# A change to a kernel

A Trainium2 kernel in raw Bass. Each change is traced through the code before it is run; then its result is given, and at the end why.

## The inputs

The reference program's inputs, by name, type and shape:

~~~text
x: float32 [32, 128, 128]
cond_256: float32 [32, 32]
L0_cond_Wq: float32 [128, 128]
L0_cond_Wk: float32 [128, 128]
L0_cond_Wv: float32 [128, 128]
L0_cond_Wo: float32 [128, 128]
L0_cond_g1w: float32 [128, 32]
L0_cond_g1b: float32 [128]
L0_cond_b1w: float32 [128, 32]
L0_cond_b1b: float32 [128]
L0_cond_g2w: float32 [128, 32]
L0_cond_g2b: float32 [128]
L0_cond_b2w: float32 [128, 32]
L0_cond_b2b: float32 [128]
L0_cond_gate_w: float32 [512, 128]
L0_cond_hid_w: float32 [512, 128]
L0_cond_out_w: float32 [128, 512]
~~~

## The kernel

This version passes the check below.

~~~python
from contextlib import ExitStack
import concourse.bass as bass
from concourse import mybir
ALU = mybir.AluOpType
ACT = mybir.ActivationFunctionType
AX = mybir.AxisListType
F32 = mybir.dt.float32
F32R = mybir.dt.float32r
BF16 = mybir.dt.bfloat16
EPS = 1e-6
def bass_cond_transformer_block(
    nc: bass.Bass,
    x: bass.AP,
    cond: bass.AP,
    mod_w: bass.AP,
    mod_b: bass.AP,
    attn_w: bass.AP,
    ffn_in_w: bass.AP,
    ffn_out_w: bass.AP,
    out: bass.AP,
):
    L, B, D = x.shape
    DT = cond.shape[0]
    H = 16
    DH = D // H
    HC = ffn_out_w.shape[1]
    NB = 4
    G = B // NB
    W = NB * L
    HQ = 4
    CH = H // HQ
    NK = NB * CH
    NP = 4
    VW = 32
    PARTS = 3
    Q_PART = [0, 0, 0, 1, 1, 2]
    K_PART = [0, 1, 2, 0, 1, 0]
    ROWS = DH * len(Q_PART)
    RAW_ROWS = 96
    SHIFT = RAW_ROWS
    STK = 16 * 2 * len(Q_PART)
    SCALE = float(DH) ** -0.5
    assert D == 128 and L == 128 and W == 512 and B % (2 * NB) == 0 and H * DH == D and HC == 4
    PV_LAG = 2
    RAW_LAG = 3
    OT, TR4, NORM, TRO, OTC, WO, X1 = 5, 7, 8, 9, 10, 10, 11
    XT2, XN2, HI2 = 14, 14, 15
    MS_SLOT, XT1, XN1 = -2, 0, 0
    HI1 = 5
    V_SLOT, VC_SLOT = 16, 18
    Q_SLOT, QHI, QREST, QMID, QLO = 15, 16, 17, 18, 20
    K_SLOT, KHI, KREST, KMID, KLO = 16, 17, 18, 19, 20
    CT_SLOT, SHIFT_SLOT = 19, 19
    FFN_SLOT = -2
    FFN_LATE = 5
    FIRST_SLOT, LAST_SLOT = -2, 20
    SLOTS = LAST_SLOT - FIRST_SLOT + 1
    HALF = NB // 2
    ctx = ExitStack()
    with ctx:
        def sb(name, shape, dt=F32):
            return ctx.enter_context(nc.sbuf_tensor(name, shape, dt))
        def bank(name):
            return ctx.enter_context(nc.psum_tensor(name, [128, 512], F32))
        def sem(name):
            return ctx.enter_context(nc.semaphore(name))
        cond_s = sb("cond_s", [DT, B])
        mod_w_s = sb("mod_w_s", [DT, 4, D])
        mod_b_s = sb("mod_b_s", [D, 4])
        attn_w_s = sb("attn_w_s", [D, 4, D])
        ffn_in_s = sb("ffn_in_s", [D, 2, HC * 128])
        ffn_out_s = sb("ffn_out_s", [128, HC, D])
        qk_hi = sb("qk_hi", [D, 2, D], F32R)
        qk_lo = sb("qk_lo", [D, 2, D], F32R)
        ffn_hi = sb("ffn_hi", [D, 2, HC * 128], F32R)
        ffn_lo = sb("ffn_lo", [D, 2, HC * 128], F32R)
        mod = sb("mod", [D, 4, B])
        ident = sb("ident", [128, 128])
        mhalf = sb("mhalf", [128, NB])
        ones = sb("ones", [H * NB, L], BF16)
        x_s = sb("x_s", [L, B * D])
        sqx = sb("sqx", [L, NB, D])
        sq1 = sb("sq1", [L, NB])
        ms1 = sb("ms1", [L, NB])
        inv1 = sb("inv1", [L, NB])
        xs1 = sb("xs1", [L, NB, D])
        xn1 = sb("xn1", [D, NB, L])
        xn1_hi = sb("xn1_hi", [D, W], F32R)
        xn1_lo = sb("xn1_lo", [D, W], F32R)
        qp = sb("qp", [D, PARTS, W], BF16)
        kp = sb("kp", [D, PARTS, W], BF16)
        q_rest = sb("q_rest", [D, W])
        k_rest = sb("k_rest", [D, W])
        qs = [sb(f"qs{u}", [128, H, W], BF16) for u in range(2)]
        ks = [sb(f"ks{u}", [128, H, W], BF16) for u in range(2)]
        va = [sb(f"va{u}", [L, NB, H, VW]) for u in range(2)]
        nmax = sb("nmax", [L, 128])
        shift = sb("shift", [H * NB, 2, L], BF16)
        p_s = sb("p_s", [L, NP, HQ * L])
        ot_s = sb("ot_s", [128, 2, CH * L])
        rden = sb("rden", [L, H])
        o_s = sb("o_s", [L, D])
        oT_s = sb("oT_s", [D, L])
        x1 = sb("x1", [L, NB, D])
        sqx1 = sb("sqx1", [L, NB, D])
        ms2 = sb("ms2", [L, NB])
        inv2 = sb("inv2", [L, NB])
        xs2 = sb("xs2", [L, NB, D])
        xn2 = sb("xn2", [D, NB, L])
        xn2_hi = sb("xn2_hi", [D, 2, NB, L], F32R)
        xn2_lo = sb("xn2_lo", [D, 2, NB, L], F32R)
        th = sb("th", [128, 2, W])
        gated = sb("gated", [128, W])
        hT = sb("hT", [128, 2, W])
        resid = sb("resid", [L, 2, NB, D])
        score = [bank("score0"), bank("score1")]
        gate_up = [bank("gate"), bank("up")]
        pv = [bank("pv0"), bank("pv1")]
        ffn_y = pv[1]
        tok = bank("tok")
        small = bank("small")
        def ffn_banks(ch):
            return score if ch == 1 else gate_up
        s_x = [sem("s_xin0"), sem("s_xin1")]
        s_xrest = sem("s_xrest")
        s_modw, s_attnw, s_ffnin, s_ffnout = sem("s_modw"), sem("s_attnw"), sem("s_ffnin"), sem("s_ffnout")
        s_stack = [sem("s_stack0"), sem("s_stack1")]
        s_shiftrow = [sem("s_shiftrow0"), sem("s_shiftrow1")]
        s_out = sem("s_out")
        s_ident0, s_ident, s_mhalf, s_va0, s_ones = (sem("s_ident0"), sem("s_ident"), sem("s_mhalf"), sem("s_va0"),
                                                     sem("s_ones"))
        s_onerows = sem("s_onerows")
        s_zeroq, s_zerok = [sem("s_zeroq0"), sem("s_zeroq1")], [sem("s_zerok0"), sem("s_zerok1")]
        s_modp, s_mod, s_whi, s_wlo = sem("s_modp"), sem("s_mod"), sem("s_whi"), sem("s_wlo")
        s_sq1 = sem("s_sq1")
        s_ms1, s_inv1, s_xs1, s_xt1, s_xn1, s_hi1, s_lo1 = (sem("s_ms1"), sem("s_inv1"), sem("s_xs1"), sem("s_xt1"),
                                                            sem("s_xn1"), sem("s_hi1"), sem("s_lo1"))
        s_v, s_va = sem("s_v"), sem("s_va")
        s_q, s_qhi, s_qrest, s_qmid, s_qlo = sem("s_q"), sem("s_qhi"), sem("s_qrest"), sem("s_qmid"), sem("s_qlo")
        s_k, s_khi, s_krest, s_kmid, s_klo = sem("s_k"), sem("s_khi"), sem("s_krest"), sem("s_kmid"), sem("s_klo")
        s_raw, s_max, s_maxT, s_shi, s_slo = sem("s_raw"), sem("s_max"), sem("s_maxT"), sem("s_shi"), sem("s_slo")
        s_score, s_exp, s_pv, s_ot, s_tr4, s_rden = (sem("s_score"), sem("s_exp"), sem("s_pv"), sem("s_ot"),
                                                     sem("s_tr4"), sem("s_rden"))
        s_o, s_oTp, s_oT, s_wo, s_x1 = sem("s_o"), sem("s_oTp"), sem("s_oT"), sem("s_wo"), sem("s_x1")
        s_ms2, s_inv2, s_xs2, s_xt2, s_xn2, s_hi2, s_lo2 = (sem("s_ms2"), sem("s_inv2"), sem("s_xs2"), sem("s_xt2"),
                                                            sem("s_xn2"), sem("s_hi2"), sem("s_lo2"))
        s_gate, s_up, s_tanh, s_gated, s_h, s_y, s_resid, s_fin = (
            sem("s_gate"), sem("s_up"), sem("s_tanh"), sem("s_gated"), sem("s_h"), sem("s_y"), sem("s_resid"),
            sem("s_fin"))
        def num(g):
            return g[0] * 2 + g[1]
        def plus(g, n):
            return (g[0] + (g[1] + n) // 2, (g[1] + n) % 2)
        def cols(g):
            return bass.ds(num(g) * W, W)
        def places(w):
            if isinstance(w[0], int):
                return {0: (HALF, NB), G: (0, HALF)}.get(num(w), (0, NB))
            return 0, NB
        def window_cols(w):
            p0, p1 = places(w)
            return bass.ds(num(w) * W + (p0 - HALF) * D, (p1 - p0) * D)
        def in_window(g, b):
            return (g[1] + (b >= HALF)) % 2, (b + HALF) % NB
        def run_steps(eng, step):
            last = (G // 2 - 1, 1)
            step(None, None, None, (0, 0))
            step(None, None, None, (0, 1))
            step(None, None, (0, 0), None)
            step(None, (0, 0), (0, 1), (1, 0))
            step((0, 0), (0, 1), (1, 0), (1, 1))
            with eng.Fori(1, G // 2 - 1) as i:
                for u in range(2):
                    step(plus((i, u), -1), (i, u), plus((i, u), 1), plus((i, u), 2))
            step(plus(last, -2), plus(last, -1), last, None)
            step(plus(last, -1), last, None, None)
            step(last, None, None, None, late=(G // 2, 0))
        def in_slot(p, c, s):
            return ([] if p is None else [(p, s + SLOTS)]) + ([] if c is None else [(c, s)])
        def windows(p, c, late):
            return ([(p, FFN_SLOT)] if p is not None else []) + (
                [(late, FFN_LATE)] if late is not None else [])
        block = ctx.enter_context(nc.Block())
        @block.sync
        def _(sp):
            def ahead(value):
                return value if isinstance(value, int) else sp.compute_val(value)
            def stack_rows(g, n, dst, parts, part_of, part, ready):
                sp.wait_ge(ready, n)
                for r in range(len(part_of)):
                    if part_of[r] == part:
                        sp.dma_start(dst[g[1]][DH * r:DH * r + DH, :, :].rearrange("d h w -> d (h w)"),
                                     parts[:, part, :]).then_inc(s_stack[g[1]], 16)
            def step(p, c, b, a, late=None):
                stores = []
                for w, _ in windows(p, c, late):
                    p0, p1 = places(w)
                    stores.append((ahead(num(w) * W + (p0 - HALF) * D), (p1 - p0) * D, ahead(num(w) + 1)))
                if c is not None:
                    scores_before, scores_done = ahead(NK * num(c)), ahead(NK * (num(c) + 1))
                if b is not None:
                    b_done = ahead(num(b) + 1)
                if a is not None:
                    a_done = ahead(num(a) + 1)
                for at, width, done in stores:
                    sp.wait_ge(s_fin, done)
                    sp.dma_start(out.rearrange("l b d -> l (b d)")[:, bass.ds(at, width)],
                                 x_s[:, bass.ds(at, width)]).then_inc(s_out, 16)
                if b is not None:
                    if c is not None:
                        sp.wait_ge(s_score, scores_before)
                    sp.wait_ge(s_shi, b_done)
                    sp.dma_start(qs[b[1]][SHIFT:SHIFT + 1, :, :].rearrange("d h w -> d (h w)"),
                                 shift[:, 0, :]).then_inc(s_shiftrow[b[1]], 16)
                    sp.wait_ge(s_slo, b_done)
                    sp.dma_start(qs[b[1]][SHIFT + 1:SHIFT + 2, :, :].rearrange("d h w -> d (h w)"),
                                 shift[:, 1, :]).then_inc(s_shiftrow[b[1]], 16)
                if a is not None:
                    if c is not None:
                        sp.wait_ge(s_score, scores_done)
                    else:
                        sp.wait_ge(s_zeroq[a[1]], 1)
                        sp.wait_ge(s_zerok[a[1]], 1)
                    stack_rows(a, a_done, qs, qp, Q_PART, 0, s_qhi)
                    stack_rows(a, a_done, qs, qp, Q_PART, 1, s_qmid)
                    stack_rows(a, a_done, ks, kp, K_PART, 0, s_khi)
                    stack_rows(a, a_done, ks, kp, K_PART, 1, s_kmid)
                    stack_rows(a, a_done, qs, qp, Q_PART, 2, s_qlo)
                    stack_rows(a, a_done, ks, kp, K_PART, 2, s_klo)
            x_cols = x.rearrange("l b d -> l (b d)")
            sp.dma_start(x_s[:, 0:W], x_cols[:, 0:W]).then_inc(s_x[0], 16)
            sp.dma_start(attn_w_s[:], attn_w).then_inc(s_attnw, 16)
            sp.dma_start(x_s[:, W:2 * W], x_cols[:, W:2 * W]).then_inc(s_x[1], 16)
            sp.dma_start(ffn_in_s[:], ffn_in_w).then_inc(s_ffnin, 16)
            sp.dma_start(ffn_out_s[:], ffn_out_w).then_inc(s_ffnout, 16)
            sp.dma_start(x_s[:, 2 * W:], x_cols[:, 2 * W:]).then_inc(s_xrest, 16)
            run_steps(sp, step)
            sp.wait_ge(s_out, 16 * (G + 1))
        @block.tensor
        def _(pe):
            def split_product(dst, w_hi, w_lo, v_hi, v_lo):
                pe.matmul(dst, w_hi, v_hi, start=True, stop=False)
                pe.matmul(dst, w_hi, v_lo, start=False, stop=False)
                return pe.matmul(dst, w_lo, v_hi, start=False, stop=True)
            def a_transpose(g, c, b):
                pe.wait_ge(s_xs1, num(g) + 1)
                pe.wait_ge(s_xn1, NB * num(g) + b)
                if c is not None and b == 0:
                    pe.wait_ge(s_x1, NB * num(c))
                if c is not None and b == 3:
                    pe.wait_ge(s_x1, NB * num(c) + 1)
                pe.transpose(small[:, 0:L], xs1[:, b, :], ident[:]).then_inc(s_xt1, 1)
            def a_values(g, c):
                pe.wait_ge(s_xn1, NB * (num(g) + 1))
                pe.wait_ge(s_va, num(g))
                if c is not None:
                    pe.wait_ge(s_ot, NB * num(c) + 3)
                for b in range(NB):
                    mm = pe.matmul(pv[0][:, b * L:(b + 1) * L], xn1[:, b, :], attn_w_s[:, 2, :], start=True, stop=True)
                mm.then_inc(s_v, 1)
            def a_query(g, c):
                if c is not None:
                    pe.wait_ge(s_exp, NK * (num(c) + 1) - 1)
                else:
                    pe.wait_ge(s_qrest, num(g))
                pe.wait_ge(s_lo1, 2 * (num(g) + 1))
                split_product(score[0][:], qk_hi[:, 0, :], qk_lo[:, 0, :], xn1_hi[:], xn1_lo[:]).then_inc(s_q, 1)
            def a_key(g, c):
                if c is not None:
                    pe.wait_ge(s_exp, NK * (num(c) + 1))
                else:
                    pe.wait_ge(s_krest, num(g))
                split_product(score[1][:], qk_hi[:, 1, :], qk_lo[:, 1, :], xn1_hi[:], xn1_lo[:]).then_inc(s_k, 1)
            def b_raw(g, p, k):
                b, ch = k // CH, k % CH
                if k == 0:
                    pe.wait_ge(s_stack[g[1]], STK * (g[0] + 1))
                    if p is not None:
                        pe.wait_ge(s_h, HC * (num(p) + 1))
                if k >= 2:
                    pe.wait_ge(s_max, NK * num(g) + k - 1)
                for j in range(HQ):
                    h = ch * HQ + j
                    mm = pe.matmul(gate_up[k % 2][:, j * L:(j + 1) * L], qs[g[1]][0:RAW_ROWS, h, b * L:(b + 1) * L],
                                   ks[g[1]][0:RAW_ROWS, h, b * L:(b + 1) * L], start=True, stop=True)
                mm.then_inc(s_raw, 1)
            def b_maxT(g, c):
                pe.wait_ge(s_max, NK * (num(g) + 1))
                pe.wait_ge(s_va, min(num(g) + 2, G) if isinstance(g[0], int) else num(g) + 2)
                if c is not None:
                    pe.wait_ge(s_ot, NB * num(c) + 3)
                pe.transpose(pv[0][:, 0:L], nmax[:], ident[:]).then_inc(s_maxT, 1)
            def c_scores(g, p, k):
                b, ch = k // CH, k % CH
                if k == 0:
                    pe.wait_ge(s_shiftrow[g[1]], 32 * (g[0] + 1))
                    pe.wait_ge(s_exp, NK * num(g))
                    ready = min(num(g) + 2, G) if isinstance(g[0], int) else num(g) + 2
                    pe.wait_ge(s_qrest, ready)
                    pe.wait_ge(s_krest, ready)
                    if p is not None:
                        pe.wait_ge(s_h, HC * num(p) + 2)
                if k >= 2:
                    pe.wait_ge(s_exp, NK * num(g) + k - 1)
                for j in range(HQ):
                    h = ch * HQ + j
                    mm = pe.matmul(score[k % 2][:, j * L:(j + 1) * L], ks[g[1]][:, h, b * L:(b + 1) * L],
                                   qs[g[1]][:, h, b * L:(b + 1) * L], start=True, stop=True)
                mm.then_inc(s_score, 1)
            def c_pv(g, p, k):
                b, ch = k // CH, k % CH
                if k == 0:
                    pe.wait_ge(s_va, num(g) + 1)
                    pe.wait_ge(s_slo, num(g) + 1)
                    pe.wait_ge(s_ot, NB * num(g))
                if k == CH and p is not None:
                    pe.wait_ge(s_fin, num(p) + 1)
                if ch == 0 and b >= 2:
                    pe.wait_ge(s_ot, NB * num(g) + b - 1)
                pe.wait_ge(s_exp, NK * num(g) + k + 1)
                for j in range(HQ):
                    h = ch * HQ + j
                    mm = pe.matmul(pv[b % 2][VW * j:VW * j + VW, ch * L:(ch + 1) * L], va[g[1]][:, b, h, :],
                                   p_s[:, k % NP, j * L:(j + 1) * L], start=True, stop=True)
                mm.then_inc(s_pv, 1)
            def c_tr4(g, b):
                pe.wait_ge(s_ot, NB * num(g) + b + 1)
                pe.wait_ge(s_o, NB * num(g) + b)
                pe.wait_ge(s_xn2, NB * num(g) + max(b - 1, 0))
                for ch in range(CH):
                    mm = pe.transpose(tok[:, ch * 128:(ch + 1) * 128], ot_s[:, b % 2, ch * L:(ch + 1) * L], ident[:])
                mm.then_inc(s_tr4, 1)
            def c_tro(g, b, a):
                pe.wait_ge(s_o, NB * num(g) + b + 1)
                pe.wait_ge(s_x1, NB * num(g) + b)
                if a is not None and b < 2:
                    pe.wait_ge(s_xn1, NB * num(a) + b + 3)
                pe.transpose(small[:, 0:L], o_s[:], ident[:]).then_inc(s_oTp, 1)
            def c_wo(g, b):
                pe.wait_ge(s_oT, NB * num(g) + b + 1)
                pe.matmul(small[:, L:2 * L], oT_s[:], attn_w_s[:, 3, :], start=True, stop=True).then_inc(s_wo, 1)
            def d_xt2(g, b):
                pe.wait_ge(s_xs2, NB * num(g) + b + 1)
                pe.wait_ge(s_o, NB * num(g) + min(b + 2, NB))
                pe.wait_ge(s_xn2, NB * num(g) + b)
                pe.transpose(tok[:, 0:L], xs2[:, b, :], ident[:]).then_inc(s_xt2, 1)
            def d_gate_up(w, c, ch):
                if ch == 0:
                    if isinstance(w[0], int):
                        pe.wait_ge(s_lo2, min(NB * num(w) + HALF, NB * G))
                        b_done = min(num(w) + 2, G)
                    else:
                        pe.wait_ge(s_lo2, NB * num(w) + HALF)
                        b_done = num(w) + 2
                    pe.wait_ge(s_max, NK * b_done)
                    pe.wait_ge(s_h, HC * num(w))
                elif ch == 1:
                    ready = min(num(w) + 3, G) if isinstance(w[0], int) else num(w) + 3
                    pe.wait_ge(s_qrest, ready)
                    pe.wait_ge(s_krest, ready)
                    pe.wait_ge(s_exp, min(NK * (num(w) + 1), NK * G) if isinstance(w[0], int) else NK * (num(w) + 1))
                    pe.wait_ge(s_h, HC * num(w))
                else:
                    before = {2: 0, 3: 2}[ch]
                    pe.wait_ge(s_gated, HC * num(w) + before + 1)
                p0, p1 = places(w)
                cs, ns = slice(ch * 128, ch * 128 + 128), slice(p0 * L, p1 * L)
                hi, lo = (x[:, w[1], p0:p1, :].rearrange("d b l -> d (b l)") for x in (xn2_hi, xn2_lo))
                gate, up = ffn_banks(ch)
                split_product(gate[:, ns], ffn_hi[:, 0, cs], ffn_lo[:, 0, cs], hi, lo).then_inc(s_gate, 1)
                if ch > 1:
                    pe.wait_ge(s_h, HC * num(w) + before + 1)
                split_product(up[:, ns], ffn_hi[:, 1, cs], ffn_lo[:, 1, cs], hi, lo).then_inc(s_up, 1)
            def d_out(w, ch):
                if ch == 0:
                    pe.wait_ge(s_ot, min(NB * (num(w) + 1), NB * G) if isinstance(w[0], int) else NB * (num(w) + 1))
                    pe.wait_ge(s_fin, num(w))
                pe.wait_ge(s_h, HC * num(w) + ch + 1)
                p0, p1 = places(w)
                for p in range(p0, p1):
                    mm = pe.matmul(ffn_y[:, p * D:(p + 1) * D], hT[:, ch % 2, p * L:(p + 1) * L], ffn_out_s[:, ch, :],
                                   start=(ch == 0 and p == p0), stop=(ch == HC - 1), skip_group_check=True)
                mm.then_inc(s_y, 1)
            def step(p, c, b, a, late=None):
                for s in range(FIRST_SLOT, LAST_SLOT + 1):
                    for w, first in windows(p, c, late):
                        if 0 <= s - first < HC:
                            d_gate_up(w, c, s - first)
                        if 0 <= s - first - 1 < HC:
                            d_out(w, s - first - 1)
                    if c is not None and 0 <= s < NK:
                        c_scores(c, p, s)
                    if c is not None and 0 <= s - PV_LAG < NK:
                        c_pv(c, p, s - PV_LAG)
                    if b is not None and 0 <= s - RAW_LAG < NK:
                        b_raw(b, p, s - RAW_LAG)
                    if a is not None and s in range(XT1, XT1 + 4 * NB, 4):
                        a_transpose(a, c, (s - XT1) // 4)
                    if a is not None and s == V_SLOT:
                        a_values(a, c)
                    for g, at in in_slot(p, c, s):
                        for n in range(NB):
                            if at == 4 * n + TR4:
                                c_tr4(g, n)
                            if at == 4 * n + TRO:
                                c_tro(g, n, a)
                            if at == 4 * n + WO:
                                c_wo(g, n)
                            if at == 4 * n + XT2:
                                d_xt2(g, n)
                    if b is not None and s == CT_SLOT:
                        b_maxT(b, c)
                    if a is not None and s == Q_SLOT:
                        a_query(a, c)
                    if a is not None and s == K_SLOT:
                        a_key(a, c)
            pe.wait_ge(s_modw, 48)
            for i in range(4):
                mm = pe.matmul(small[:, i * B:(i + 1) * B], mod_w_s[:, i, :], cond_s[:], start=True, stop=True)
            mm.then_inc(s_modp, 1)
            pe.wait_ge(s_mod, 4)
            pe.wait_ge(s_ident, 1)
            pe.wait_ge(s_attnw, 16)
            pe.wait_ge(s_ffnout, 16)
            pe.wait_ge(s_wlo, 2)
            pe.wait_ge(s_onerows, 64)
            run_steps(pe, step)
        @block.scalar
        def _(act):
            def a_norm(g, b):
                act.wait_ge(s_xt1, NB * num(g) + b + 1)
                if b == 0:
                    act.wait_ge(s_v, num(g))
                    act.wait_ge(s_lo1, 2 * num(g))
                act.activation(xn1[:, b, :], small[:, 0:L], ACT.Identity,
                               scale=mod[:, 0, bass.ds(num(g) * NB + b, 1)],
                               bias=mod[:, 1, bass.ds(num(g) * NB + b, 1)]).then_inc(s_xn1, 1)
            def a_values(g, c):
                act.wait_ge(s_v, num(g) + 1)
                if c is not None:
                    act.wait_ge(s_pv, NK * (num(c) + 1))
                act.activation(va[g[1]][:, :, :, 0:DH].rearrange("l b h d -> l (b h) d"),
                               pv[0][:].rearrange("l (n d) -> l n d", d=DH), ACT.Copy).then_inc(s_va, 1)
            def a_high(g, ready, src, dst, done):
                act.wait_ge(ready, num(g) + 1)
                before = plus(g, -1)
                if not (isinstance(g[0], int) and num(g) == 0):
                    act.wait_ge(s_stack[before[1]], STK * (before[0] + 1))
                act.activation(dst[:, 0, :], src[:], ACT.Copy).then_inc(done, 1)
            def a_middle(g, ready, rest, dst, done):
                act.wait_ge(ready, num(g) + 1)
                act.activation(dst[:, 1, :], rest[:], ACT.Copy).then_inc(done, 1)
            def c_exp(g, k):
                act.wait_ge(s_score, NK * num(g) + k + 1)
                if k == 0:
                    act.wait_ge(s_pv, NK * num(g))
                if k >= NP:
                    act.wait_ge(s_pv, NK * num(g) + k - NP + 1)
                act.activation(p_s[:, k % NP, :], score[k % 2][:], ACT.Exp, scale=SCALE).then_inc(s_exp, 1)
            def c_ot(g, b):
                act.wait_ge(s_pv, NK * num(g) + CH * (b + 1))
                if b >= 2:
                    act.wait_ge(s_tr4, NB * num(g) + b - 1)
                else:
                    act.wait_ge(s_tr4, NB * num(g))
                act.activation(ot_s[:, b % 2, :], pv[b % 2][:], ACT.Copy).then_inc(s_ot, 1)
            def c_oT(g, b):
                act.wait_ge(s_oTp, NB * num(g) + b + 1)
                act.wait_ge(s_wo, NB * num(g) + b)
                act.activation(oT_s[:], small[:, 0:L], ACT.Copy).then_inc(s_oT, 1)
            def d_norm(g, b):
                act.wait_ge(s_xt2, NB * num(g) + b + 1)
                act.wait_ge(s_lo2, NB * num(g))
                act.activation(xn2[:, b, :], tok[:, 0:L], ACT.Identity,
                               scale=mod[:, 2, bass.ds(num(g) * NB + b, 1)],
                               bias=mod[:, 3, bass.ds(num(g) * NB + b, 1)]).then_inc(s_xn2, 1)
            def d_tanh(w, ch):
                act.wait_ge(s_gate, HC * num(w) + ch + 1)
                if ch < 2:
                    act.wait_ge(s_gated, HC * num(w))
                else:
                    act.wait_ge(s_gated, HC * num(w) + ch - 1)
                ns = slice(places(w)[0] * L, places(w)[1] * L)
                act.activation(th[:, ch % 2, ns], ffn_banks(ch)[0][:, ns], ACT.Tanh, scale=0.5).then_inc(s_tanh, 1)
            def step(p, c, b, a, late=None):
                for s in range(FIRST_SLOT, LAST_SLOT + 1):
                    for w, first in windows(p, c, late):
                        if 0 <= s - first < HC:
                            d_tanh(w, s - first)
                    for g, at in in_slot(p, c, s):
                        for n in range(NB):
                            if at == 4 * n + OTC:
                                c_oT(g, n)
                    if c is not None and 0 <= s < NK:
                        c_exp(c, s)
                    for g, at in in_slot(p, c, s):
                        for n in range(NB):
                            if at == 4 * n + OT:
                                c_ot(g, n)
                            if at == 4 * n + XN2:
                                d_norm(g, n)
                    if a is not None and s in range(XN1, XN1 + 4 * NB, 4):
                        a_norm(a, (s - XN1) // 4)
                    if a is not None and s == VC_SLOT:
                        a_values(a, c)
                    if a is not None and s == QHI:
                        a_high(a, s_q, score[0], qp, s_qhi)
                    if a is not None and s == QMID:
                        a_middle(a, s_qrest, q_rest, qp, s_qmid)
                    if a is not None and s == KHI:
                        a_high(a, s_k, score[1], kp, s_khi)
                    if a is not None and s == KMID:
                        a_middle(a, s_krest, k_rest, kp, s_kmid)
            act.dma_start(mod_w_s[:], mod_w).then_inc(s_modw, 16)
            act.dma_start(cond_s[:], cond).then_inc(s_modw, 16)
            act.dma_start(mod_b_s[:], mod_b).then_inc(s_modw, 16)
            act.wait_ge(s_ones, 1)
            for u in range(2):
                act.wait_ge(s_zerok[u], 1)
                for row in (SHIFT, SHIFT + 1):
                    act.dma_start(ks[u][row:row + 1, :, :].rearrange("d h w -> d (h w)"), ones[:]).then_inc(s_onerows, 16)
            act.wait_ge(s_mod, 4)
            act.wait_ge(s_va0, 4)
            run_steps(act, step)
        @block.vector
        def _(dve):
            def a_mean(g, c):
                if c is None:
                    dve.wait_ge(s_x[g[1]], 16)
                else:
                    dve.wait_ge(s_xrest, 16)
                dve.wait_ge(s_ms1, num(g))
                for b in range(NB):
                    xb = x_s[:, bass.ds(num(g) * W + b * D, D)]
                    dve.scalar_tensor_tensor(out=sqx[:, b, :], in0=xb, scalar=1.0 / D, in1=xb, op0=ALU.mult, op1=ALU.mult,
                                             accum_out=sq1[:, b:b + 1]).then_inc(s_sq1, 1)
                dve.wait_ge(s_sq1, NB * (num(g) + 1))
                dve.tensor_scalar(ms1[:], sq1[:], EPS, None, ALU.add).then_inc(s_ms1, 1)
            def a_hi(g, n):
                dve.wait_ge(s_xn1, NB * num(g) + 2 * n + 2)
                if n == 0:
                    dve.wait_ge(s_k, num(g))
                    dve.wait_ge(s_lo1, 2 * num(g))
                dve.tensor_copy(xn1_hi[:, 2 * n * L:2 * (n + 1) * L],
                                xn1[:, 2 * n:2 * n + 2, :].rearrange("d b l -> d (b l)")).then_inc(s_hi1, 1)
            def a_rest(g, src, parts, rest, high, lowest, done):
                dve.wait_ge(high, num(g) + 1)
                dve.wait_ge(lowest, num(g))
                dve.tensor_tensor(rest[:], src[:], parts[:, 0, :], ALU.subtract).then_inc(done, 1)
            def b_max(g, k):
                b, ch = k // CH, k % CH
                dve.wait_ge(s_raw, NK * num(g) + k + 1)
                if k == 0:
                    dve.wait_ge(s_maxT, num(g))
                heads = nmax[:, ch * HQ * NB:(ch + 1) * HQ * NB].rearrange("l (j b) -> l j b", b=NB)
                dve.tensor_reduce(heads[:, :, b], gate_up[k % 2][:].rearrange("l (j m) -> l j m", j=HQ),
                                  AX.X, ALU.max, negate=True).then_inc(s_max, 1)
            def b_shift(g):
                dve.wait_ge(s_maxT, num(g) + 1)
                before = plus(g, -1)
                if not (isinstance(g[0], int) and num(g) == 0):
                    dve.wait_ge(s_shiftrow[before[1]], 32 * (before[0] + 1))
                dve.tensor_copy(shift[:, 0, :], pv[0][0:H * NB, 0:L]).then_inc(s_shi, 1)
                dve.wait_ge(s_shi, num(g) + 1)
                dve.tensor_tensor(shift[:, 1, :], pv[0][0:H * NB, 0:L], shift[:, 0, :],
                                  ALU.subtract).then_inc(s_slo, 1)
            def c_norm(g, b):
                dve.wait_ge(s_tr4, NB * num(g) + b + 1)
                heads = tok[:].rearrange("l (h v) -> l h v", v=VW)
                dve.reciprocal(rden[:], heads[:, :, DH]).then_inc(s_rden, 1)
                dve.wait_ge(s_rden, NB * num(g) + b + 1)
                dve.wait_ge(s_oTp, NB * num(g) + b)
                dve.tensor_tensor(o_s[:].rearrange("l (h d) -> l h d", h=H), heads[:, :, 0:DH],
                                  rden[:].unsqueeze(2).to_broadcast([L, H, DH]), ALU.mult).then_inc(s_o, 1)
            def c_x1(g, b):
                dve.wait_ge(s_wo, NB * num(g) + b + 1)
                if b == 0:
                    dve.wait_ge(s_resid, 2 * num(g))
                dve.tensor_tensor(x1[:, b, :], small[:, L:2 * L], x_s[:, bass.ds(num(g) * W + b * D, D)],
                                  ALU.add).then_inc(s_x1, 1)
                dve.wait_ge(s_x1, NB * num(g) + b + 1)
                dve.wait_ge(s_ms2, NB * num(g))
                dve.tensor_tensor_reduce(sqx1[:, b, :], x1[:, b, :], x1[:, b, :], 1.0 / D, EPS, ALU.mult, ALU.add,
                                         ms2[:, b:b + 1]).then_inc(s_ms2, 1)
            def d_hi(g, b):
                dve.wait_ge(s_xn2, NB * num(g) + b + 1)
                if b == HALF:
                    dve.wait_ge(s_up, HC * num(g))
                    dve.wait_ge(s_lo2, NB * num(g) + HALF)
                u, p = in_window(g, b)
                dve.tensor_copy(xn2_hi[:, u, p, :], xn2[:, b, :]).then_inc(s_hi2, 1)
            def d_hidden(w, ch):
                ns = slice(places(w)[0] * L, places(w)[1] * L)
                dve.wait_ge(s_tanh, HC * num(w) + ch + 1)
                dve.wait_ge(s_h, HC * num(w) + ch)
                dve.scalar_tensor_tensor(out=gated[:, ns], in0=th[:, ch % 2, ns], scalar=1.0, in1=ffn_banks(ch)[0][:, ns],
                                         op0=ALU.add, op1=ALU.mult).then_inc(s_gated, 1)
                dve.wait_ge(s_up, HC * num(w) + ch + 1)
                dve.wait_ge(s_gated, HC * num(w) + ch + 1)
                if ch < 2:
                    dve.wait_ge(s_y, HC * num(w))
                else:
                    dve.wait_ge(s_y, HC * num(w) + ch - 1)
                dve.scalar_tensor_tensor(out=hT[:, ch % 2, ns], in0=gated[:, ns], scalar=0.5, in1=ffn_banks(ch)[1][:, ns],
                                         op0=ALU.mult, op1=ALU.mult).then_inc(s_h, 1)
            def d_final(w):
                p0, p1 = places(w)
                dve.wait_ge(s_y, HC * (num(w) + 1))
                if isinstance(w[0], int) and num(w) == G:
                    dve.wait_ge(s_resid, 2 * G)
                else:
                    dve.wait_ge(s_resid, 2 * num(w) + 1)
                dve.tensor_tensor(x_s[:, window_cols(w)], ffn_y[:, p0 * D:p1 * D],
                                  resid[:, w[1], p0:p1, :].rearrange("l b d -> l (b d)"), ALU.add).then_inc(s_fin, 1)
            def step(p, c, b, a, late=None):
                for s in range(FIRST_SLOT, LAST_SLOT + 1):
                    if a is not None and s == MS_SLOT:
                        a_mean(a, c)
                    for w, first in windows(p, c, late):
                        if 0 <= s - first < HC:
                            d_hidden(w, s - first)
                        if s == first + HC:
                            d_final(w)
                    for g, at in in_slot(p, c, s):
                        for n in range(NB):
                            if at == 4 * n + NORM:
                                c_norm(g, n)
                            if at == 4 * n + X1:
                                c_x1(g, n)
                            if at == 4 * n + HI2:
                                d_hi(g, n)
                    if b is not None and 0 <= s - RAW_LAG < NK:
                        b_max(b, s - RAW_LAG)
                    if a is not None and s in (HI1, HI1 + 8):
                        a_hi(a, (s - HI1) // 8)
                    if b is not None and s == SHIFT_SLOT:
                        b_shift(b)
                    if a is not None and s == QREST:
                        a_rest(a, score[0], qp, q_rest, s_qhi, s_qlo, s_qrest)
                    if a is not None and s == KREST:
                        a_rest(a, score[1], kp, k_rest, s_khi, s_klo, s_krest)
            dve.memset(qs[0][:].bitcast(F32), 0.0).then_inc(s_zeroq[0], 1)
            dve.memset(ones[:], 1.0).then_inc(s_ones, 1)
            dve.wait_ge(s_modp, 1)
            dve.wait_ge(s_modw, 48)
            for i in range(4):
                dve.tensor_scalar(mod[:, i, :], small[:, i * B:(i + 1) * B], mod_b_s[:, i:i + 1], None,
                                  ALU.add).then_inc(s_mod, 1)
            dve.wait_ge(s_attnw, 16)
            dve.tensor_copy(qk_hi[:], attn_w_s[:, 0:2, :]).then_inc(s_whi, 1)
            dve.wait_ge(s_mhalf, 2)
            dve.wait_ge(s_ffnin, 16)
            dve.tensor_copy(ffn_hi[:], ffn_in_s[:]).then_inc(s_whi, 1)
            run_steps(dve, step)
        @block.gpsimd
        def _(pool):
            def a_inv(g):
                pool.wait_ge(s_ms1, num(g) + 1)
                pool.wait_ge(s_xs1, num(g))
                pool.tensor_tensor(inv1[:], ms1[:], mhalf[:], ALU.pow).then_inc(s_inv1, 1)
            def a_scale(g):
                pool.wait_ge(s_inv1, num(g) + 1)
                pool.wait_ge(s_xt1, NB * num(g))
                pool.tensor_tensor(xs1[:], x_s[:, cols(g)].rearrange("l (b d) -> l b d", b=NB),
                                   inv1[:].unsqueeze(2).to_broadcast([L, NB, D]), ALU.mult).then_inc(s_xs1, 1)
            def a_lo(g, n):
                pool.wait_ge(s_hi1, 2 * num(g) + n + 1)
                if n == 0:
                    pool.wait_ge(s_k, num(g))
                at = slice(2 * n * L, 2 * (n + 1) * L)
                pool.tensor_tensor(xn1_lo[:, at], xn1[:, 2 * n:2 * n + 2, :].rearrange("d b l -> d (b l)"),
                                   xn1_hi[:, at].bitcast(F32), ALU.subtract).then_inc(s_lo1, 1)
            def a_lowest(g, rest, parts, mid, done):
                pool.wait_ge(mid, num(g) + 1)
                before = plus(g, -1)
                if not (isinstance(g[0], int) and num(g) == 0):
                    pool.wait_ge(s_stack[before[1]], STK * (before[0] + 1))
                pool.tensor_tensor(parts[:, 2, :], rest[:], parts[:, 1, :], ALU.subtract).then_inc(done, 1)
            def d_inv(g, b):
                pool.wait_ge(s_ms2, NB * num(g) + b + 1)
                pool.wait_ge(s_xs2, NB * num(g))
                pool.tensor_tensor(inv2[:, b:b + 1], ms2[:, b:b + 1], mhalf[:, 0:1], ALU.pow).then_inc(s_inv2, 1)
            def d_scale(g, b):
                pool.wait_ge(s_inv2, NB * num(g) + b + 1)
                pool.wait_ge(s_xt2, NB * num(g))
                pool.tensor_tensor(xs2[:, b, :], x1[:, b, :], inv2[:, b:b + 1].to_broadcast([L, D]),
                                   ALU.mult).then_inc(s_xs2, 1)
            def d_lo(g, b):
                pool.wait_ge(s_hi2, NB * num(g) + b + 1)
                if b == HALF:
                    pool.wait_ge(s_up, HC * num(g))
                u, p = in_window(g, b)
                pool.tensor_tensor(xn2_lo[:, u, p, :], xn2[:, b, :], xn2_hi[:, u, p, :].bitcast(F32),
                                   ALU.subtract).then_inc(s_lo2, 1)
            def d_resid(g, b):
                pool.wait_ge(s_x1, NB * num(g) + b + HALF)
                if b == HALF:
                    pool.wait_ge(s_fin, num(g))
                u, p = in_window(g, b)
                pool.tensor_tensor(resid[:, u, p:p + HALF, :], x1[:, b:b + HALF, :],
                                   x_s[:, bass.ds(num(g) * W + b * D, HALF * D)].rearrange("l (b d) -> l b d", b=HALF),
                                   ALU.add).then_inc(s_resid, 1)
            def step(p, c, b, a, late=None):
                for s in range(FIRST_SLOT, LAST_SLOT + 1):
                    for g, at in in_slot(p, c, s):
                        for n in range(NB):
                            if at == 4 * n + X1:
                                d_inv(g, n)
                                d_scale(g, n)
                            if at == 4 * n + HI2:
                                d_lo(g, n)
                            if at == 4 * n + X1 + 2 and n % HALF == HALF - 1:
                                d_resid(g, n + 1 - HALF)
                    if a is not None and s == MS_SLOT:
                        a_inv(a)
                        a_scale(a)
                    if a is not None and s in (HI1, HI1 + 8):
                        a_lo(a, (s - HI1) // 8)
                    if a is not None and s == QLO:
                        a_lowest(a, q_rest, qp, s_qmid, s_qlo)
                    if a is not None and s == KLO:
                        a_lowest(a, k_rest, kp, s_kmid, s_klo)
            pool.memset(ident[:], 0.0).then_inc(s_ident0, 1)
            pool.memset(mhalf[:], -0.5).then_inc(s_mhalf, 1)
            pool.memset(nmax[:], 0.0).then_inc(s_mhalf, 1)
            pool.memset(ks[0][:].bitcast(F32), 0.0).then_inc(s_zerok[0], 1)
            pool.wait_ge(s_ident0, 1)
            pool.affine_select(out=ident[:], in_=ident[:], compare_op=ALU.not_equal, fill=1.0, base=0,
                               pattern=[[-1, 128]], channel_multiplier=1).then_inc(s_ident, 1)
            pool.memset(qs[1][:].bitcast(F32), 0.0).then_inc(s_zeroq[1], 1)
            pool.memset(ks[1][:].bitcast(F32), 0.0).then_inc(s_zerok[1], 1)
            pool.wait_ge(s_whi, 1)
            pool.tensor_tensor(qk_lo[:], attn_w_s[:, 0:2, :], qk_hi[:].bitcast(F32), ALU.subtract).then_inc(s_wlo, 1)
            for u in range(2):
                pool.memset(va[u][:], 0.0).then_inc(s_va0, 1)
                pool.wait_ge(s_va0, 2 * u + 1)
                pool.memset(va[u][:, :, :, DH:DH + 1], 1.0).then_inc(s_va0, 1)
            pool.wait_ge(s_whi, 2)
            pool.tensor_tensor(ffn_lo[:], ffn_in_s[:], ffn_hi[:].bitcast(F32), ALU.subtract).then_inc(s_wlo, 1)
            pool.wait_ge(s_mhalf, 2)
            run_steps(pool, step)
def kernel(x, cond_256, L0_cond_Wq, L0_cond_Wk, L0_cond_Wv, L0_cond_Wo, L0_cond_g1w, L0_cond_g1b, L0_cond_b1w,
           L0_cond_b1b, L0_cond_g2w, L0_cond_g2b, L0_cond_b2w, L0_cond_b2b, L0_cond_gate_w, L0_cond_hid_w,
           L0_cond_out_w):
    import numpy as np
    import concourse.bacc as bacc
    from concourse.bass_utils import run_bass_kernel_spmd
    heads, dim = 16, 128
    x, cond = np.asarray(x), np.asarray(cond_256)
    wq, wk, wv, wo = (np.asarray(w) for w in (L0_cond_Wq, L0_cond_Wk, L0_cond_Wv, L0_cond_Wo))
    def dim_head(w):
        return w.reshape(heads, dim // heads, dim).transpose(1, 0, 2).reshape(dim, dim)
    hid = np.asarray(L0_cond_gate_w).shape[0]
    arrays = {
        "x": x.transpose(1, 0, 2),
        "cond": cond.T,
        "mod_w": np.stack([np.asarray(w).T for w in (L0_cond_g1w, L0_cond_b1w, L0_cond_g2w, L0_cond_b2w)], axis=1),
        "mod_b": np.stack([np.asarray(b) for b in (L0_cond_g1b, L0_cond_b1b, L0_cond_g2b, L0_cond_b2b)], axis=1),
        "attn_w": np.stack([dim_head(wq).T, dim_head(wk).T, wv.T, wo.T], axis=1),
        "ffn_in_w": np.stack([np.asarray(L0_cond_gate_w).T, np.asarray(L0_cond_hid_w).T], axis=1),
        "ffn_out_w": np.asarray(L0_cond_out_w).T.reshape(hid // 128, 128, dim).transpose(1, 0, 2),
    }
    arrays = {f"in_{n}": np.ascontiguousarray(a) for n, a in arrays.items()}
    nc = bacc.Bacc("TRN2", target_bir_lowering=False, num_devices=1)
    aps = [nc.dram_tensor(n, a.shape, mybir.dt.from_np(a.dtype), kind="ExternalInput").ap() for n, a in arrays.items()]
    batch, length, _ = x.shape
    out = nc.dram_tensor("out_y", (length, batch, dim), F32, kind="ExternalOutput").ap()
    bass_cond_transformer_block(nc, *aps, out)
    r = run_bass_kernel_spmd(nc, [arrays], core_ids=[0])
    return np.ascontiguousarray(r.results[0]["out_y"].transpose(1, 0, 2))
~~~

## The check

Each version is built for the chip and then run in the instruction-level simulator with its race detector on. The run must end, and the outputs must be finite and agree with the reference within bounds. A version can fail by a data race, a semaphore race, a deadlock, NaN or inf, wrong values, a read of memory that it has not written, or a refusal by the build. The simulator fills memory that was never written with NaN and refuses most reads of bytes that still belong to an earlier tile. The race detector takes semaphore waits and drains, with what follows from them, as order. Queue order serves between TensorE's matmuls and transposes, except in the row-tile case below; on another engine it does not order a compute instruction's write after an earlier compute instruction's read, whatever the distance. It also counts as data races, when nothing orders them, two engines on one PSUM bank and 32-partition quadrant, reads included; two matmuls from different row tiles of one tiling mode into one bank and quadrant; and two Pool instructions in which different Q7 cores both read or both write the same 16 partitions, the cores being counted from each operand's start partition. A wait on an engine's compute instruction covers its earlier compute instructions. Most reads of SBUF or PSUM bytes last written under another tensor's name are refused, padding included.

## Change 1, to the kernel above

~~~diff
--- before.py
+++ after.py
@@ -47,9 +47,9 @@
     XT2, XN2, HI2 = 14, 14, 15
     MS_SLOT, XT1, XN1 = -2, 0, 0
     HI1 = 5
-    V_SLOT, VC_SLOT = 16, 18
-    Q_SLOT, QHI, QREST, QMID, QLO = 15, 16, 17, 18, 20
-    K_SLOT, KHI, KREST, KMID, KLO = 16, 17, 18, 19, 20
+    V_SLOT, VC_SLOT = 20, 20
+    Q_SLOT, QHI, QREST, QMID, QLO = 15, 16, 18, 19, 20
+    K_SLOT, KHI, KREST, KMID, KLO = 16, 18, 19, 20, 20
     CT_SLOT, SHIFT_SLOT = 19, 19
     FFN_SLOT = -2
     FFN_LATE = 5
@@ -250,11 +250,11 @@
                 if c is not None and b == 3:
                     pe.wait_ge(s_x1, NB * num(c) + 1)
                 pe.transpose(small[:, 0:L], xs1[:, b, :], ident[:]).then_inc(s_xt1, 1)
-            def a_values(g, c):
+            def a_values(g, b):
                 pe.wait_ge(s_xn1, NB * (num(g) + 1))
                 pe.wait_ge(s_va, num(g))
-                if c is not None:
-                    pe.wait_ge(s_ot, NB * num(c) + 3)
+                if b is not None:
+                    pe.wait_ge(s_slo, num(b) + 1)
                 for b in range(NB):
                     mm = pe.matmul(pv[0][:, b * L:(b + 1) * L], xn1[:, b, :], attn_w_s[:, 2, :], start=True, stop=True)
                 mm.then_inc(s_v, 1)
@@ -286,8 +286,9 @@
                 mm.then_inc(s_raw, 1)
             def b_maxT(g, c):
                 pe.wait_ge(s_max, NK * (num(g) + 1))
-                pe.wait_ge(s_va, min(num(g) + 2, G) if isinstance(g[0], int) else num(g) + 2)
-                if c is not None:
+                if c is None:
+                    pe.wait_ge(s_va, 2)
+                else:
                     pe.wait_ge(s_ot, NB * num(c) + 3)
                 pe.transpose(pv[0][:, 0:L], nmax[:], ident[:]).then_inc(s_maxT, 1)
             def c_scores(g, p, k):
@@ -310,7 +311,7 @@
             def c_pv(g, p, k):
                 b, ch = k // CH, k % CH
                 if k == 0:
-                    pe.wait_ge(s_va, num(g) + 1)
+                    pe.wait_ge(s_va, min(num(g) + 2, G) if isinstance(g[0], int) else num(g) + 2)
                     pe.wait_ge(s_slo, num(g) + 1)
                     pe.wait_ge(s_ot, NB * num(g))
                 if k == CH and p is not None:
@@ -386,18 +387,19 @@
                     for w, first in windows(p, c, late):
                         if 0 <= s - first < HC:
                             d_gate_up(w, c, s - first)
-                        if 0 <= s - first - 1 < HC:
-                            d_out(w, s - first - 1)
                     if c is not None and 0 <= s < NK:
                         c_scores(c, p, s)
                     if c is not None and 0 <= s - PV_LAG < NK:
                         c_pv(c, p, s - PV_LAG)
+                    for w, first in windows(p, c, late):
+                        if 0 <= s - first - 1 < HC:
+                            d_out(w, s - first - 1)
                     if b is not None and 0 <= s - RAW_LAG < NK:
                         b_raw(b, p, s - RAW_LAG)
                     if a is not None and s in range(XT1, XT1 + 4 * NB, 4):
                         a_transpose(a, c, (s - XT1) // 4)
                     if a is not None and s == V_SLOT:
-                        a_values(a, c)
+                        a_values(a, b)
                     for g, at in in_slot(p, c, s):
                         for n in range(NB):
                             if at == 4 * n + TR4:
@@ -616,11 +618,6 @@
                 for s in range(FIRST_SLOT, LAST_SLOT + 1):
                     if a is not None and s == MS_SLOT:
                         a_mean(a, c)
-                    for w, first in windows(p, c, late):
-                        if 0 <= s - first < HC:
-                            d_hidden(w, s - first)
-                        if s == first + HC:
-                            d_final(w)
                     for g, at in in_slot(p, c, s):
                         for n in range(NB):
                             if at == 4 * n + NORM:
@@ -629,6 +626,11 @@
                                 c_x1(g, n)
                             if at == 4 * n + HI2:
                                 d_hi(g, n)
+                    for w, first in windows(p, c, late):
+                        if 0 <= s - first < HC:
+                            d_hidden(w, s - first)
+                        if s == first + HC:
+                            d_final(w)
                     if b is not None and 0 <= s - RAW_LAG < NK:
                         b_max(b, s - RAW_LAG)
                     if a is not None and s in (HI1, HI1 + 8):
~~~

### Trace

1. The hunks in order.
 - Slots: V_SLOT 16→20, VC_SLOT 18→20, QMID 17→18 by name order (QREST 16→17 region: now Q_SLOT 15, QHI 16, QREST 18, QMID 19, QLO 20), and K_SLOT 16, KHI 18, KREST 19, KMID 20, KLO 20. These touch `pv[0]`, `xn1`, `va`, `score[0/1]`, `qp`, `kp`, `q_rest`, `k_rest`.
 - PE `a_values`: waits `s_slo >= num(b)+1` in place of `s_ot`. Touches `pv[0]`.
 - PE `b_maxT`: `s_va >= 2` only when c is None, else only `s_ot`. Touches `pv[0]`.
 - PE `c_pv`: `s_va` wait becomes num(g)+2, capped at G for static g.
 - PE `step`: `d_out` moves after `c_scores` and `c_pv`. Touches `pv[1]`, `hT`.
 - DVE `step`: `d_hidden` and `d_final` move after `c_norm`, `c_x1`, `d_hi`. Touches `gated`, `hT`, `x_s`, `o_s`, `x1`, `xn2_hi`.

2. Slot 20 on PE, steady step (p,c,b,a). In slot order: `c_pv` ended at slot 17, `b_raw` at 18, `b_maxT` at 19, `a_values` at 20. ACT `a_values` at 20, DVE `b_shift` at 19. So the `pv[0]` chain is c's pv for place 2, ACT c_ot(c,2), maxT(b), b_shift (s_slo), values(a), ACT va copy, then the next step's c_pv.

3. Is `pv[0]` free when `b_maxT` writes? c_ot(c,2) sits at slot 4·2+5=13 and gives s_ot = 4·num(c)+3, which the wait names. The former values copy: values of group b were made in the previous step, and their ACT copy must precede. Next step's c_pv(k=0) waits s_va ≥ num(c)+2 = num(b)+1, covering values(b), and precedes b_maxT in PE order. PE waits block the queue, so the copy is done. Closed when c is not None.

4. With c None and b present: step(None,None,(0,0),None) has b=(0,0), a=None; s_va≥2 is needed. Values of (0,0) and (0,1) come from steps 1 and 2. At step 3 b_maxT waits s_va ≥ 2, met by ACT's earlier steps. Steps with c present begin at step(None,(0,0),(0,1),(1,0)), c=(0,0): wait s_va ≥ 2, met. Closed.

5. `a_values` in steps 1 and 2 (b None): waits s_xn1≥4 and s_va≥num(g). Step 1 num 0, step 2 num 1: s_va≥1 from step 1's ACT copy. Order with later: step 4 a=(1,0), num 2: s_va≥2 and s_slo≥num(0,1)+1=2. b_shift(0,1) runs on DVE at slot 19 of that step, after maxT(0,1) at PE slot 19. No cycle: maxT needs s_max for b, raw ended at slot 18. Closed.

6. Does dropping `s_ot` in `a_values` leave pv[0] exposed to ACT's read? s_slo(b) follows s_maxT(b), which followed s_ot = 4num(c)+3 on PE. PE itself waited that. Place 3 of c uses pv[1]. Closed. ACT `a_values` still waits s_pv ≥ NK(num(c)+1); c_pv ended at slot 17, earlier on PE, so it is met.

7. c_pv k=0 wait for dynamic g: num(g)+2 where in the loop c=(i,u), b=num+1, a=num+2. s_va at entry: values through num(c)+1 are made in the previous step (its a = num(c)+1), so count = num(c)+2. Exactly met. Static: step 4 c=(0,0) needs 2; step 5 c=(0,1) needs 3, values(1,0) made in step 4. Last ones: c=plus(last,-1), num G-2: min(G,G)=G, values(last) made in the last loop trip, i=G/2-2, u=1, a = plus(·,2) = (G/2-1,1)=last. Met. last: capped at G. Closed.

8. ACT order at slot 20 with the new places: ACT slot order: c_oT, c_exp, c_ot, d_norm, a_norm, a_values(20), a_high Q(16), a_middle Q(19), a_high K(18), a_middle K(20). In slot 20: `a_values` precedes `a_middle` K. ACT `a_values` waits s_v, whose PE matmul waits s_slo(b), from DVE slot 19. DVE slot 19: c_x1(c,2), d_hi(c,1), b_max none, b_shift, then a_rest K (KREST 19). b_shift needs maxT at PE slot 19, needing s_max for all k; DVE b_max through slot 18. DVE slot 18 a_rest Q waits s_qhi from ACT slot 16, needing s_q. Could s_q be delayed? PE a_query is slot 15, waits s_exp≥NK(num(c)+1)-1: exp k=14 at ACT slot 14. And s_lo1. Fine. DVE slot 19 waits s_khi from ACT 18, needing s_k from PE slot 16, waiting s_exp 16 at ACT slot 15. Closed.

9. PE order at slot 20: `a_values` comes before `in_slot` items. PE slots 19 b_maxT is late in slot 19. Are there items before it that need later ones? in_slot for c at slots up to 20: c_tr4(c,3) at 19; it waits s_ot≥4num(c)+4 (ACT c_ot at 17), s_o ≥ 4num(c)+3 (DVE c_norm(c,2) at 16) and s_xn2 ≥ 4num(c)+2. d_norm(c,1) is ACT slot 18, from d_xt2(c,1) at PE 18, from s_xs2 at Pool slot 15 and s_o≥4num+3. Closed. d_xt2(c,0) at slot 14 waits s_o≥2 (DVE c_norm(c,1) at 12). Fine.
 ACT at slot 18: d_norm(c,1) then KHI. Was KHI's slot 17; the score[1] evacuation is later only. Does anything on DVE need KHI earlier? DVE slot 18: d_hi(c,0) at slot 15, d_hi(c,1) at 19 needs ACT 18. Closed.

10. Pool: QLO 20, KLO 20 unchanged, but in one slot: Q's then K's. s_qmid from ACT 19, s_kmid from ACT 20 after a_values. Pool slot 19's d_lo(c,1) waits DVE. X1+2 slot 13+4n=17 for d_resid. Nothing later-slot on ACT waits Pool in slot 20. Closed. SP's order waits qhi, qmid, khi, kmid, qlo, klo: all produced without SP in this step? a_high waits s_stack of the previous group, issued in SP's previous step. SP also waits s_score scores_done first. Closed.

11. Next-step users of score banks: c_scores waits s_qrest and s_krest, DVE slots 18 and 19; with a=num(c)+2 the next c needs num(c)+3. Formula num(g)+2 with g the next c equals a's count+1. Closed. `q_rest` rewrite waits s_qlo ≥ num(g); `qp[:,1]` rewrite in a_middle follows a_high's s_stack wait in the same ACT queue. Closed.

12. `d_out` after `c_pv`. FFN window at FFN_SLOT -2: d_gate_up slots -2..1, d_out slots -1..2 for p. d_final at DVE slot 2. pv[1] = ffn_y; c_pv places with b%2=1 begin at k=4, slot 6, waiting s_fin≥num(p)+1. c_pv(k=0) at slot 2 now precedes d_out(3) at slot 2. c_pv(0) waits s_va, s_slo, s_ot≥4num(c), s_exp k=0. Does any need d_out(3) first? s_ot≥4num(c) is ACT c_ot(p,3), in in_slot (p, s+23): slot 17 of the c step, so no carry. s_slo(c) previous step. c_scores(0) slot 0 waits s_h≥4num(p)+2; DVE d_hidden(1) at slot -1. c_scores(2) at slot 2 waits s_exp k=1, ACT slot 1: c_exp(0) at 0, d_tanh(3) at slot 1 precedes. d_tanh(3) waits s_gate ch 3, PE slot 1. Closed.
 c_scores(1) at slot 1 comes before d_out(2); d_out(ch) needs s_h ch+1. d_gate_up(2) at slot 0 waits s_gated ch 0, and up waits s_h 1. d_gate_up(3) waits s_gated 3, s_h 3. DVE d_hidden(2) needs s_y ≥ 4num(w)+1, d_out(0), PE slot -1. d_hidden(3) at slot 1 needs s_y+2: d_out(1) at PE slot 0, after c_scores(0). c_scores(0) waits s_exp(prev), s_h 2: no need of d_out(1). Closed.

13. DVE: `d_hidden` now follows p's carried tail. Carried items (p at s+23): slots -2..: at=21..; NORM 9+4·3=21 → slot -2 c_norm(p,3); X1 n=3 at 23 → slot 0; HI2 n=2 at 23 → slot 0, n=3 at 27 → slot 4. Window p in slots -2..1 previously came before them in the same slot. DVE slot -2 now: c_norm(p,3), then d_hidden(0). c_norm(p,3) waits s_tr4 ≥ 4num(p)+4, from PE c_tr4(p,3) at at=19, previous step. s_oTp≥4num(p)+3: c_tro(p,2) at at=17. Closed.
 Slot 0: c_x1(p,3) waits s_wo n=3 at at=22 → PE slot -1, in `in_slot`, after d_gate_up(1), d_out(0) in that PE slot. PE slot -1 d_out(0) waits s_h≥1: DVE d_hidden(0) at slot -2, and s_ot ≥4(num(p)+1). Closed. c_wo(p,3) waits s_oT from ACT slot -1 after d_tanh(1), needing s_gate 2. c_tro(p,3) at 21 → PE slot -2.
 d_hi(p,2) slot 0 waits s_xn2 n=2 at ACT at 22 → slot -1, from d_xt2(p,2) PE slot -1, needing s_o≥4, s_xs2 n=2 (Pool 19), s_xn2≥2. As b==HALF it waits s_up ≥ 4num(p), all of the previous window, and s_lo2≥4num+2. Closed.
 DVE slot 0 delaying d_hidden(2): PE slot 0 needs d_gate_up(2): s_gated 1, s_h 1, from DVE slot -2. PE slot 0 c_scores waits s_h 2, DVE slot -1. None needs DVE slot 0. Closed.

14. Slot -1 in DVE: at=22, nothing for DVE. Late window at FFN_LATE 5..8, d_out 6..9: final step p=last, c None; c_x1(p,3) slot 0, d_hi(p,3) slot 4, before slot 5. `late` d_gate_up waits s_lo2 all, Pool slot 4. Closed.
 d_final(p) at slot 2 waits s_y 4: PE slot 2 d_out(3) after c_scores(2) and c_pv(0). Its DVE neighbour in slot 2: none carried (at 25). c_pv(0) needs s_exp(0). Closed; c_tr4 needs s_ot later. b_max slot 3 on.
 `d_resid` second pair at at=25 → Pool slot 2 waits s_x1≥4num+4 and s_fin ≥ num(p); d_final(p) waits 2num+1 only. Closed.

15. Races from the moves: `gated`/`hT`/`x_s` accesses carry their own waits. c_x1(p,3) reads x_s of group p's place 3; d_final(p) in window p writes cols num·W-256..+256, i.e. places 0,1 of p. c_x1(p,0/1) and a_mean reads of those columns precede: s_resid≥2num+1 followed s_x1≥2 of p, which covers DVE's reads. The pool's a_scale read of those columns was seen through s_xs1 to s_x1 chain. Unchanged by the diff.
 d_gate_up(w,ch=1) writes score banks in slot -1 and waits s_qrest, s_krest num(w)+3 = through group a of the previous step. ch 0 writes gate_up, waits s_max b_done. Unchanged.

16. PV with s_va in `va` reuse: ACT a_values(a) writes va[a%2], same buffer as c; waits s_pv ≥ NK(num(c)+1). Closed. xn1 reuse: a_norm b==0 waits s_v ≥ num(g); PE a_transpose in the next step at slot 0 needs s_xn1; ACT slot 0 needs s_v from PE slot 20 of the previous step. Closed. small/shift: maxT(b) next waits? pv[0] read by b_shift ordered before values by s_slo; then values' copy before the next c_pv by s_va. In steps with a None, b present: step(..., c, last, None): b_shift then the next c_pv waits s_slo≥num(c)+1 = the count of that b. Step 3 (b only) the same. PE c_pv in the G-loop waits s_slo≥num(c)+1, met.
 PSUM bank: values on partitions 0–127 while DVE reads pv[0] 0–63: ordered by s_slo, since s_slo's instruction also reads it last.

17. Semaphore monotony: no increment changed; each wait names one producer. Weighing: the riskiest new access is PE's `b_maxT` write to `pv[0]` without the `s_va` wait, closed by `pe.wait_ge(s_va, ... num(g) + 2)` in `c_pv` earlier on the same queue. No cycle was found in the reordered slots. The forecast is a pass.

Verdict before the run: it passes the check (chance of passing: 85 in 100).

### Result

The version passed the check.

## Why change 1 passed

A near version failed with a data race:

~~~text
PsumBankConflict: PSUM bank conflict (core 0): PE WRITE(pv0) and the earlier Activation READ(pv0) both use PSUM bank 4, partitions 0-31, and nothing orders them: the earlier instruction is Activation instruction #24 and engine PE is only synchronized with Activation instructions through #22.
Prior Instruction I-3008 : ACT Activation wait:S[s_v]>=2 out=[dt.float32@va1_set:[[2048, 128], [32, 64], [1, 8]]] in=[dt.float32@pv0_set:[[512, 128], [1, 512]], 0, 1, 0] func=ActivationFunctionType.Copy  update:S[s_va]++1
[cut]
~~~

From that version to this one:

~~~diff
--- before.py
+++ after.py
@@ -287,6 +287,7 @@
             def b_maxT(g, c):
                 pe.wait_ge(s_max, NK * (num(g) + 1))
-                pe.wait_ge(s_va, num(g) + 1)
-                if c is not None:
+                if c is None:
+                    pe.wait_ge(s_va, 2)
+                else:
                     pe.wait_ge(s_ot, NB * num(c) + 3)
                 pe.transpose(pv[0][:, 0:L], nmax[:], ident[:]).then_inc(s_maxT, 1)
~~~

The easiest place to break is the third startup call, `step(None, None, (0, 0), None)`. It has no `c`, so no `c_pv` comes before `b_maxT` on the PE queue. The transpose into `pv[0][:, 0:L]` is PE's next write of `pv[0]` after the value matmuls of groups (0,0) and (0,1). Activation copies each result out of `pv[0]`, and the second copy raises `s_va` to 2. The added line `pe.wait_ge(s_va, 2)` makes PE wait for that copy.

The near version had `pe.wait_ge(s_va, num(g) + 1)`. For g = (0,0) that is 1, which the first copy already meets. Its message names the second: I-3008 waits `S[s_v]>=2`, writes `va1`, reads `pv0`, and PE WRITE(pv0) is unordered after it. The PE instruction is cut from the message, but the only wait that the repair adds stands before this transpose.

When `c` is present, `c_pv` at k = 0 has already waited `num(g) + 2` copies on PE, and `s_ot` at `NB * num(c) + 3` covers Activation's later read of `pv[0]`. In `a_values`, `pe.wait_ge(s_slo, num(b) + 1)` keeps the new values behind both of `b_shift`'s reads.

The rule, from the check's text, is that two engines must not access one bank and 32-partition quadrant when nothing orders them, reads included; the PSUM page says that they must not do so at once.

On a chip. No chip run of this version is shown, and a pass in the simulator leaves that open.

The trace in hindsight. Step 4 decided it: for group (0,0) in the call without `c`, "s_va≥2 is needed". Step 17 named only the steady case, closed by `c_pv`.

False steps:
- Step 1: "QMID 17→18" and "QREST 16→17"; the diff moves QREST 17→18 and QMID 18→19.
- Step 5: "waits s_xn1≥4" holds for step 1 only; in step 2 the wait is `NB * (num(g) + 1)` = 8.
- Step 12: `c_scores(2)` "waits s_exp k=1, ACT slot 1"; its count is NK·num+1, met by `c_exp(0)` in Activation slot 0.
- Step 13: "NORM 9+4·3=21 → slot -2"; NORM is 8, so `c_norm(p,3)` is at slot 20 of the previous step and is not carried. TRO is 9.
- Step 13: "None needs DVE slot 0"; `a_transpose` at PE slot 0 waits `NB * num(c)`, whose last increment is `c_x1(p,3)` there. No cycle follows, as `c_x1(p,3)` and `d_hi(p,2)` before it wait on nothing later than slot -1 of PE and Activation.
- Step 15: "i.e. places 0,1 of p"; the columns from num·W-256 also hold places 2 and 3 of the group before. `d_final`'s wait on `s_resid` covers the reads of those too.

To carry over. When a wait on another engine's PSUM read is moved to an instruction that some startup calls do not issue, recount the startup calls without it, taking the number of copies already issued there rather than the group's own index.
